# Reordering of the first batch's prologue across four engines: weight loads, work-bank order, projections, stack loads and the next batch's x load

A Trainium2 kernel in raw Bass, reviewed for correctness before it was run.

## The reference

~~~python
import numpy as np
import jax
import jax.numpy as jnp
def _softmax(x, axis=-1):
    return jax.nn.softmax(x, axis=axis)
def _gelu(x):
    return jax.nn.gelu(x, approximate=True)
def _silu(x):
    return jax.nn.silu(x)
def _sigmoid(x):
    return jax.nn.sigmoid(x)
def _layernorm(x, axis=-1, eps=1e-05):
    m = jnp.mean(x, axis=axis, keepdims=True)
    v = jnp.var(x, axis=axis, keepdims=True)
    return (x - m) / jnp.sqrt(v + eps)
def _scatter_add(tgt, idx, src, axis=0):
    return tgt.at[idx].add(src)
def _segment_sum(src, seg, n):
    return jax.ops.segment_sum(src, seg, n)
kernel_name = 'mk_adaln_ffn_d1_seqx_r4_5651e8'
def setup_inputs(seed: int=0):
    np.random.seed(seed)
    _w = jnp.asarray
    def _rec_inputs():
        import jax
        import jax.numpy as jnp
        _rk = jax.random.key(seed)
        x = 7.22e-05 + 1 * jax.random.normal(jax.random.fold_in(_rk, 1), (8, 512, 256), jnp.float32)
        _lenS = 512 - jax.random.randint(jax.random.fold_in(_rk, 7), (8,), 0, max(1, 512 // 4) + 1, jnp.int32)
        _lenS2 = 512 - jax.random.randint(jax.random.fold_in(_rk, 8), (8,), 0, max(1, 512 // 4) + 1, jnp.int32)
        cond_2048 = 0.997298 + 0.498944 * jax.random.normal(jax.random.fold_in(_rk, 11), (8, 512), jnp.float32)
        return (x, cond_2048)
    x, cond_2048 = _rec_inputs()
    def _L0_cond_setup():
        import jax, jax.numpy as jnp
        import numpy as np
        EPS_IN = 1e-05
        EPS_DM = 1e-08
        def _dcoef(weight, style):
            return jax.lax.rsqrt(jnp.einsum('oi,bi->bo', jnp.square(weight), jnp.square(style)) + EPS_DM)
        key = jax.random.key(seed)
        ks = jax.random.split(key, 7)
        B, S, H = (8, 256, 256)
        lim = 1.0 / np.sqrt(H)
        u = lambda k, shp: jax.random.uniform(k, shp, jnp.float32, -lim, lim)
        return {'x': jax.random.normal(ks[0], (B, S, H), jnp.float32), 'q_weight': u(ks[1], (H, H)), 'k_weight': u(ks[2], (H, H)), 'v_weight': u(ks[3], (H, H)), 'w_weight': u(ks[4], (H, H)), 'u_weight': u(ks[5], (H, H)), 'styles': jax.random.normal(ks[6], (B, 2 * H), jnp.float32) * 0.5 + 1.0, 'num_heads': 16}
    _L0_cond_all = _L0_cond_setup()
    _L0_cond_in = {k: v for k, v in _L0_cond_all.items() if k in ('q_weight', 'k_weight', 'v_weight', 'w_weight', 'u_weight')}
    del _L0_cond_all
    def _L0_ffn_setup():
        import jax, jax.numpy as jnp
        import numpy as np
        INT8_MAX = 127.0
        def _absmax_scale(x, axes):
            amax = jnp.max(jnp.abs(x), axis=axes, keepdims=True)
            return jnp.maximum(amax, 1e-12) / INT8_MAX
        key = jax.random.key(seed)
        k1, k2 = jax.random.split(key)
        lhs = jax.random.normal(k1, (4, 2048, 256), dtype=jnp.float32)
        rhs = jax.random.normal(k2, (256, 256), dtype=jnp.float32)
        return {'lhs': lhs, 'rhs': rhs}
    _L0_ffn_all = _L0_ffn_setup()
    _L0_ffn_in = {k: v for k, v in _L0_ffn_all.items() if k in ('rhs',)}
    del _L0_ffn_all
    return {'x': x, 'cond_2048': cond_2048, 'L0_cond_q_weight': _L0_cond_in['q_weight'], 'L0_cond_k_weight': _L0_cond_in['k_weight'], 'L0_cond_v_weight': _L0_cond_in['v_weight'], 'L0_cond_w_weight': _L0_cond_in['w_weight'], 'L0_cond_u_weight': _L0_cond_in['u_weight'], 'L0_ffn_rhs': _L0_ffn_in['rhs']}
def reference(x, cond_2048, L0_cond_q_weight, L0_cond_k_weight, L0_cond_v_weight, L0_cond_w_weight, L0_cond_u_weight, L0_ffn_rhs):
    import jax
    import jax.numpy as jnp
    def _L0_cond_ref(x, q_weight, k_weight, v_weight, w_weight, u_weight, styles, num_heads):
        import jax, jax.numpy as jnp
        import numpy as np
        EPS_IN = 1e-05
        EPS_DM = 1e-08
        def _dcoef(weight, style):
            return jax.lax.rsqrt(jnp.einsum('oi,bi->bo', jnp.square(weight), jnp.square(style)) + EPS_DM)
        B, S, H = x.shape
        nh = num_heads
        d = H // nh
        scale = jnp.asarray(d, x.dtype) ** (-0.5)
        s1 = styles[:, :H]
        s2 = styles[:, H:]
        x = x * s1[:, None, :]
        mu = jnp.mean(x, axis=-1, keepdims=True)
        var = jnp.mean(jnp.square(x - mu), axis=-1, keepdims=True)
        x = (x - mu) * jax.lax.rsqrt(var + EPS_IN)
        q_dc = _dcoef(q_weight, s1)
        k_dc = _dcoef(k_weight, s1)
        v_dc = _dcoef(v_weight, s1)
        w_dc = _dcoef(w_weight, s2)
        u_dc = _dcoef(u_weight, s2)
        def heads(t):
            return t.reshape(B, S, nh, d).transpose(0, 2, 1, 3)
        q = heads(jnp.einsum('bsh,oh->bso', x, q_weight) * q_dc[:, None, :])
        k = heads(jnp.einsum('bsh,oh->bso', x, k_weight) * k_dc[:, None, :])
        v_flat = jnp.einsum('bsh,oh->bso', x, v_weight) * v_dc[:, None, :] * s2[:, None, :]
        skip = v_flat
        v = heads(v_flat)
        attn = jnp.einsum('bhqd,bhkd->bhqk', q, k) * scale
        attn = jax.nn.softmax(attn, axis=-1)
        out = jnp.einsum('bhqk,bhkd->bhqd', attn, v).transpose(0, 2, 1, 3).reshape(B, S, H)
        out = jnp.einsum('bsh,oh->bso', out, w_weight) * w_dc[:, None, :]
        skip = jnp.einsum('bsh,oh->bso', skip, u_weight) * u_dc[:, None, :]
        return out + skip
    def _L0_ffn_ref(lhs, rhs):
        import jax, jax.numpy as jnp
        import numpy as np
        INT8_MAX = 127.0
        def _absmax_scale(x, axes):
            amax = jnp.max(jnp.abs(x), axis=axes, keepdims=True)
            return jnp.maximum(amax, 1e-12) / INT8_MAX
        lhs_scale = _absmax_scale(lhs, (2,))
        rhs_scale = _absmax_scale(rhs, (0,))
        q_lhs = jnp.clip(jnp.round(lhs / lhs_scale), -INT8_MAX, INT8_MAX).astype(jnp.int8)
        q_rhs = jnp.clip(jnp.round(rhs / rhs_scale), -INT8_MAX, INT8_MAX).astype(jnp.int8)
        acc = jax.lax.dot_general(q_lhs, q_rhs, (((2,), (0,)), ((), ())), preferred_element_type=jnp.int32)
        return acc.astype(jnp.float32) * lhs_scale * rhs_scale
    x = x + _L0_ffn_ref(_L0_cond_ref(x, L0_cond_q_weight, L0_cond_k_weight, L0_cond_v_weight, L0_cond_w_weight, L0_cond_u_weight, cond_2048, 16), L0_ffn_rhs)
    return x
_drawn_inputs = setup_inputs
def setup_inputs(seed=0):
    import zlib
    import numpy as np
    out = dict(_drawn_inputs(seed))
    spreads = {}
    factors = {}
    for name, (base, spread) in spreads.items():
        noise = np.random.default_rng([zlib.crc32(name.encode()), seed]).standard_normal(out[name].shape)
        drawn = base * np.exp(spread * noise) if base else spread * noise
        out[name] = jnp.asarray(drawn.astype(out[name].dtype))
    for name, factor in factors.items():
        out[name] = (out[name] * factor).astype(out[name].dtype)
    return out
~~~

## The kernel before

This version passed the check below.

Parts that the change does not touch are left out, as marked.

~~~python
from contextlib import ExitStack
import concourse.bass as bass
from concourse import mybir
F32 = mybir.dt.float32
F32R = mybir.dt.float32r
BF16 = mybir.dt.bfloat16
I32 = mybir.dt.int32
ALU = mybir.AluOpType
ACT = mybir.ActivationFunctionType
AX = mybir.AxisListType
P = 128
INT8_MAX = 127.0
MAGIC = 1.5 * 2.0 ** 23
EPS_NORM, EPS_DEMOD, EPS_AMAX = 1e-5, 1e-8, 1e-12
SAFE_SCORE = 60.0
Q_PARTS = (0, 0, 1)
K_PARTS = (0, 1, 0)
PART_PRODUCTS = ((0, 0), (0, 1), (1, 0))
WQ, WK, WV, WW, WU = range(5)
class Tally:
    def __init__(self):
        self.count = 0
# ... lines 23 to 51 left out
def adaln_ffn_kernel(nc, x, cond, wq, wk, wv, ww, wu, rhs, out):
    B, S, H = x.shape
    NH, D = 16, H // 16
    KT = S // P
    HC = H // P
    G = NH // 4
    HG = P // D
    NB = len(Q_PARTS)
    BIAS = NB * D
    ROWS = BIAS + 2
    HALF = P // 2
    NP = NH // 2
    GP = NP // HC
    DV = 32
    ROUNDS = G * KT
    UNITS = 2 * ROUNDS
    SUPER = ROUNDS // 2
    RING = 3
    NW = 3
    M_USES = NH * KT + 1
    STACK = 2 * 2 * NB * 16
    SHIFT = 2 * 2 * 16
    ORDER = [("cond", 0, 0), ("sums", 0, 0), ("sums", 0, 1), ("xt", 0, 0), ("xt", 0, 1), ("rows", 0, 0), ("rows", 0, 1),
             ("fold", 0, 0), ("norms", 0, 0), ("v", 0, 0)]
    PROLOGUE_USES = len(ORDER)
    USES_BY = []
    for t in range(B):
        for fill in step_fills(t, B - 1):
            ORDER += fill
        USES_BY.append(len(ORDER))
    ORDER += ([("on", B - 1, 3), ("ot", B - 1, 0), ("ot", B - 1, 1), ("y", B - 1, 0), ("y", B - 1, 1)]
              + [("yqt", B - 1, 0), ("yqt", B - 1, 1), ("ffn", B - 1, 0), ("ffn", B - 1, 1)])
    USE = {key: n for n, key in enumerate(ORDER)}
    assert len(USE) == len(ORDER)
    zero_dram = nc.dram_tensor("zero_dram", (2, NP, S), F32).ap()
    rows_dram = nc.dram_tensor("rows_dram", (B, 3, H), F32).ap()
    ctx = ExitStack()
    with ctx:
        def sb(name, shape, dt=F32):
            return ctx.enter_context(nc.sbuf_tensor(name, shape, dt))
        def sem(name):
            return ctx.enter_context(nc.semaphore(name))
# ... lines 94 to 160 left out
        scores = ctx.enter_context(nc.psum_tensor("scores", [P, 4, S], F32))
        o_acc = ctx.enter_context(nc.psum_tensor("o_acc", [P, S], F32))
        work = ctx.enter_context(nc.psum_tensor("work", [P, NW, S], F32))
# ... lines 164 to 197 left out
        def _(sp):
            def load_x(a):
                sp.dma_start(x_sb[:, :, :], x[a].rearrange("(k p) h -> p k h", p=P)).then_inc(x_loaded, 16)
                sp.dma_start(rows[:, 0, :], cond[a, 0:H].partition_broadcast(P)).then_inc(style_loaded, 16)
            def load_rows(a):
                sp.dma_start(rows[:, 1:4, :], rows_dram[a].partition_broadcast(P)).then_inc(rows_loaded, 16)
            def load_residual(z):
                sp.dma_start(x_res[:, :, :], x[z].rearrange("(k p) h -> p k h", p=P)).then_inc(res_loaded, 16)
# ... lines 206 to 208 left out
            def zero_shift(par):
                for e in range(2):
                    sp.dma_start(q_stack[e * HALF + BIAS:e * HALF + ROWS, par, :, :].bitcast(F32), zero_dram[:, :, :]
                                 ).then_inc(zero_loaded[par], 16)
            def load_stack(a, n, part):
                g, is_k = n // 2, n % 2
                stack, which = (k_stack, K_PARTS) if is_k else (q_stack, Q_PARTS)
                wait((hi_ready, low_ready)[part], a * 4 + (n + 1))
                for j in range(NB):
                    if which[j] == part:
                        for e in range(2):
                            rows_of = slice(e * HALF + j * D, e * HALF + (j + 1) * D)
                            sp.dma_start(stack[rows_of, a % 2, g * GP:(g + 1) * GP, :].bitcast(F32),
                                         parts[e * HALF:(e + 1) * HALF, n, part, :].bitcast(F32)
                                         ).then_inc(stack_loaded[g], 16)
            def load_shift(a):
                wait(flag_ready, a + 1)
# ... lines 226 to 228 left out
                with sp.Else():
# ... lines 230 to 232 left out
                    for j in range(2):
                        for e in range(2):
                            row = e * HALF + BIAS + j
                            sp.dma_start(q_stack[row:row + 1, a % 2, :, :].bitcast(F32),
                                         shift[e * NP:(e + 1) * NP, j, :].bitcast(F32)).then_inc(shift_loaded, 16)
                sp.nop()
            first = x[0].rearrange("(k p) h -> p k h", p=P)
            sp.dma_start(x_sb[:, 0:2, :], first[:, 0:2, :]).then_inc(first_x[0], 16)
            sp.dma_start(rows[:, 0, :], cond[0, 0:H].partition_broadcast(P)).then_inc(style_loaded, 16)
            sp.dma_start(x_sb[:, 2:4, :], first[:, 2:4, :]).then_inc(first_x[1], 16)
            sp.dma_start(w_nat[WU], wu.rearrange("(c p) i -> p c i", p=P)).then_inc(w_loaded[WU], 16)
            sp.dma_start(rhs_nat, rhs.rearrange("(c p) o -> p c o", p=P)).then_inc(rhs_loaded, 16)
            sp.wait_ge(demod_rows_ready, 1)
            sp.dma_start(rows_dram[:, :, :], demod_rows[:, :, :]).then_inc(rows_stored, 16)
            sp.wait_ge(q_cleared[0], 1)
            for part in range(2):
                load_stack(0, 0, part)
            sp.wait_ge(rows_stored, 16)
            load_rows(0)
            for part in range(2):
                load_stack(0, 2, part)
            load_shift(0)
            load_x(1)
            sp.wait_ge(q_cleared[1], 1)
            sp.wait_ge(k_cleared, 2)
            sp.wait_ge(zero_stored, 16)
            for t in range(B):
                a, y = t + 1, t - 2
                if 2 <= a < B:
                    wait(exp_done, t * UNITS)
                    zero_shift(a % 2)
                if y >= 0:
                    wait(res_added, 2 * y)
                    load_residual(y)
                if a < B:
# ... lines 268 to 270 left out
                    if a + 1 < B:
                        wait(xt_ready, (a + 1) * 2)
                        load_x(a + 1)
                    for n in range(4):
# ... lines 275 to 287 left out
        def _(pool):
# ... lines 289 to 294 left out
            nc.gpsimd.memset(zero_rows, 0.0).then_inc(pool_setup, 1)
            nc.gpsimd.memset(k_stack[:, 0, :, :].bitcast(F32), 1.0).then_inc(k_cleared, 1)
            pool.wait_ge(pool_setup, 3)
            nc.gpsimd.dma_start(zero_dram.rearrange("j h t -> (j h) t"), zero_rows).then_inc(zero_stored, 16)
# ... lines 299 to 304 left out
            def demodulation():
# ... lines 306 to 308 left out
                v_cols = cols[:, :, 2:4].rearrange("p b c -> p c b")
                pool.wait_ge(inverse_ready, 1)
                nc.gpsimd.tensor_tensor(square, root, root, ALU.mult).then_inc(demod_step, 1)
                pool.wait_ge(demod_step, 1)
# ... lines 313 to 332 left out
            def square(a, n):
                pool.wait_ge(hi_ready, a * 4 + (n + 1))
                nc.gpsimd.tensor_tensor(squares[:, n, :], parts[:, n, 0, :], parts[:, n, 0, :], ALU.mult
                                        ).then_inc(squares_ready, 1)
# ... lines 337 to 348 left out
            demodulation()
            pool.wait_ge(w_loaded[WV], 16)
            scale_values(0)
            for n in range(4):
                square(0, n)
            nc.gpsimd.memset(k_stack[:, 1, :, :].bitcast(F32), 1.0).then_inc(k_cleared, 1)
            nc.gpsimd.memset(q_stack[:, 1, :, :].bitcast(F32), 0.0).then_inc(q_cleared[1], 1)
            inverse_root(1)
            pool.wait_ge(ww_ready, 1)
            for t in range(B):
                a, y = t + 1, t - 2
                if y >= 0:
                    pool.wait_ge(work_ready, USE[("y", y, 1)] + 1)
                demodulate_output(t)
                if a < B:
# ... lines 364 to 370 left out
                    store(y)
                if a + 1 < B:
                    inverse_root(a + 1)
            add_residual(B - 2)
            store(B - 2)
            add_residual(B - 1)
        @block.scalar
        def _(act):
            act.dma_start(cond_nat, cond[:, :]).then_inc(cond_loaded, 16)
            for m, w in ((WQ, wq), (WK, wk), (WV, wv), (WW, ww)):
                act.dma_start(w_nat[m], w.rearrange("(c p) i -> p c i", p=P)).then_inc(w_loaded[m], 16)
            act.wait_ge(const_ready, 2)
            nc.scalar.activation(table[:, :], ones[:, 0:1], ACT.Sqrt)
            def squared(m):
                act.wait_ge(weight_ready, m + 1)
                nc.scalar.activation(w_sq[:, m, :, :], first_bank(m).rearrange("p (c o) -> p c o", c=HC), ACT.Square
                                     ).then_inc(w_sq_ready, 1)
            def rounded(m, dst, done):
                nc.scalar.activation(dst, first_bank(m).rearrange("p (c o) -> p c o", c=HC), ACT.Copy).then_inc(done, 1)
            def roots(chunks, done):
                act.wait_ge(demod_summed, done)
                nc.scalar.activation(demod[:, chunks, :], demod_sum[:, chunks, :], ACT.Sqrt).then_inc(root_ready, 1)
            squared(WQ)
            rounded(WQ, qk_w[:, 0, WQ, :, :], split_hi)
            squared(WK)
            rounded(WK, qk_w[:, 0, WK, :, :], split_hi)
            roots(slice(0, 2 * HC), 1)
            squared(WV)
            squared(WW)
            squared(WU)
            rounded(WV, vs_w[:, 0, :, 0:H], split_hi)
            rounded(WW, ww_t[:, :, :], ww_ready)
            rounded(WU, wu_t[:, :, :], wu_ready)
            roots(slice(2 * HC, 5 * HC), 2)
            nc.scalar.activation(table[:, :], ones[:, 0:1], ACT.Exp)
            for c in range(HC):
                use = USE[("xt", 0, c)]
                act.wait_ge(work_ready, use + 1)
                nc.scalar.activation(x_t[:, 0, c, :], work[:, use % NW, :], ACT.Copy).then_inc(first_hi, 1)
            def high_part(a, n):
                if a == 0:
                    bank = scores[:, n, :]
                    act.wait_ge(first_ready, n + 1)
                    if n == 0:
                        act.wait_ge(cols_ready, 1)
                else:
                    use = USE[("k" if n % 2 else "q", a, n // 2)]
                    bank = work[:, use % NW, :]
                    act.wait_ge(work_ready, use + 1)
                    act.wait_ge(stack_loaded[n // 2], a * STACK)
                scale = cols[:, a, n // 2:n // 2 + 1] if n % 2 == 0 else 1.0
                nc.scalar.activation(parts[:, n, 0, :], bank, ACT.Copy, scale=scale).then_inc(hi_ready, 1)
            def load_first_keys(n, part):
                act.wait_ge((hi_ready, low_ready)[part], n + 1)
                act.sem_inc(spare, 1)
                for j in range(NB):
                    if K_PARTS[j] == part:
                        for e in range(2):
                            rows_of = slice(e * HALF + j * D, e * HALF + (j + 1) * D)
                            act.dma_start(k_stack[rows_of, 0, n // 2 * GP:(n // 2 + 1) * GP, :].bitcast(F32),
                                          parts[e * HALF:(e + 1) * HALF, n, part, :].bitcast(F32)
                                          ).then_inc(stack_loaded[n // 2], 16)
            def exponentials(r):
                for u in (2 * r, 2 * r + 1):
                    act.wait_ge(st_ready, u + 1)
                    if u % 2 == 0 and r >= RING:
                        act.wait_ge(pv_done, r - RING + 1)
                    pair = 2 * (u % 2)
                    nc.scalar.activation(probs[:, r % RING, pair:pair + 2, :], scores[:, pair:pair + 2, :],
                                         ACT.Exp).then_inc(exp_done, 1)
            def save_o(group):
                act.wait_ge(pv_done, KT * (group + 1))
                if group >= G:
                    act.wait_ge(work_ready, USE[("on", group // G - 1, group % G)] + 1)
                nc.scalar.activation(o_t[:, group % G, :], o_acc[:, :], ACT.Copy).then_inc(o_saved, 1)
            high_part(0, 0)
            high_part(0, 1)
            act.wait_ge(k_cleared, 1)
            load_first_keys(1, 0)
            high_part(0, 2)
            load_first_keys(1, 1)
            high_part(0, 3)
            load_first_keys(3, 0)
            use = USE[("fold", 0, 0)]
            act.wait_ge(work_ready, use + 1)
            nc.scalar.activation(vs_w[:, 0, :, H:2 * H], work[:, use % NW, :].rearrange("p (c o) -> p c o", c=HC), ACT.Copy
                                 ).then_inc(first_hi, 1)
            load_first_keys(3, 1)
            act.wait_ge(zero_stored, 16)
            act.sem_inc(spare, 1)
            for t in range(B):
                a = t + 1
                for i in range(SUPER):
                    exponentials(t * ROUNDS + 2 * i)
                    if i == 0 and t > 0:
                        save_o(t * G - 1)
                    if i in (2, 4, 6):
# ... lines 468 to 478 left out
            for kind, done in (("ot", ot_ready), ("yqt", yqt_ready)):
                for i in range(2):
                    use = USE[(kind, B - 1, i)]
                    act.wait_ge(work_ready, use + 1)
                    bank = work[:, use % NW, :].rearrange("p (c t) -> p c t", c=HC)
                    if kind == "ot":
                        nc.scalar.activation(o_t2[:, i, :, :], bank, ACT.Copy).then_inc(done, 1)
                    else:
                        nc.scalar.activation(y_qt[:, :, 2 * i * P:2 * (i + 1) * P], bank, ACT.Copy, bias=-MAGIC
                                             ).then_inc(done, 1)
        @block.vector
        def _(dve):
# ... lines 491 to 495 left out
            def ready(*key):
                use = USE[key]
                assert use == taken.count, key
                taken.count += 1
                dve.wait_ge(work_ready, use + 1)
                return work[:, use % NW, :]
            def split(hi, lo, value):
                link(nc.vector.tensor_copy(hi, value))
                link(nc.vector.tensor_tensor(lo, value, hi, ALU.subtract))
            def modulate(a):
                dve.wait_ge(x_loaded, a * 16)
                dve.wait_ge(style_loaded, a * 16 + 16)
                link(nc.vector.tensor_tensor(x_sb[:, :, :], x_sb[:, :, :],
                                             rows[:, 0, :].unsqueeze(1).broadcast_to([P, KT, H]), ALU.mult))
            def measure():
                for k in range(KT):
                    last = nc.vector.bn_stats(stats[:, k, :], x_sb[:, k, :])
# ... lines 513 to 524 left out
            def features(a, c):
                split(x_t[:, 0, c, :], x_t[:, 1, c, :], ready("xt", a, c))
                dve.sem_inc(work_freed, 1)
                dve.sem_inc(xt_ready, 1)
            def low_part(a, n):
                g = n // 2
                bank = scores[:, n, :] if a == 0 else ready("k" if n % 2 else "q", a, g)
                dve.wait_ge(hi_ready, a * 4 + (n + 1))
                if n % 2:
                    nc.vector.tensor_tensor(parts[:, n, 1, :], bank, parts[:, n, 0, :], ALU.subtract
                                            ).then_inc(low_ready, 1)
                else:
                    nc.vector.scalar_tensor_tensor(parts[:, n, 1, :], bank, cols[:, a, g:g + 1],
                                                   parts[:, n, 0, :], ALU.mult, ALU.subtract
                                                   ).then_inc(low_ready, 1)
                if a > 0:
                    dve.wait_ge(low_ready, a * 4 + (n + 1))
                    dve.sem_inc(work_freed, 1)
            def skip_matrix(a):
# ... lines 544 to 547 left out
            def v_and_skip(b, k):
# ... lines 549 to 556 left out
                dve.sem_inc(work_freed, 1)
            def largest_norms(a):
                dve.wait_ge(norms_summed, a + 1)
                nc.vector.reduce_max(norm_max[:, :], work[:, USE[("norms", a, 0)] % NW, :], AX.X
# ... lines 561 to 573 left out
            def row_shift(a):
# ... lines 575 to 579 left out
                with dve.Else():
                    for k in range(KT):
                        for h in range(NH):
                            n = k * NH + h
                            dve.wait_ge(m_ready, a * M_USES + (n + 1))
                            nc.vector.reduce_max(row_max[:, k, h:h + 1], work[:, n % NW, :], AX.X).then_inc(m_freed, 1)
                    dve.wait_ge(m_ready, a * M_USES + M_USES)
                    m_t = work[0:NH, 0, :]
# ... lines 588 to 639 left out
            def right_features():
# ... lines 641 to 643 left out
                link(nc.vector.tensor_scalar(rhs_scale[:, :], rhs_amax[:, :], EPS_AMAX, 1.0 / INT8_MAX,
                                             ALU.max, ALU.mult))
                link(nc.vector.reciprocal(rhs_inv[:, :], rhs_scale[:, :]))
                for c in range(HC):
                    link(nc.vector.tensor_scalar(rhs_t[:, c, :], rhs_t[:, c, :], rhs_inv[:, c:c + 1], -INT8_MAX,
                                                 ALU.mult, ALU.max))
                link(nc.vector.tensor_scalar(rhs_t[:, :, :], rhs_t[:, :, :], INT8_MAX, MAGIC, ALU.min, ALU.add))
                for c in range(HC):
                    last = nc.vector.tensor_scalar(rhs_diag[:, c, :], ident[:, :], rhs_scale[:, c:c + 1], None, ALU.mult)
                last.then_inc(rhs_ready, 1)
            def right_integers():
                nc.vector.tensor_scalar(rhs_q[:, :, :], ready("rhs", 0, 1).rearrange("p (c o) -> p c o", c=HC), MAGIC,
                                        None, ALU.subtract).then_inc(work_freed, 1)
            def right_scales():
                nc.vector.tensor_copy(rhs_scale_row[:, :], ready("rhs", 0, 2)[:, 0:H]).then_inc(work_freed, 1)
            nc.vector.memset(q_stack[:, 0, :, :].bitcast(F32), 0.0).then_inc(q_cleared[0], 1)
            link(nc.vector.memset(head_ones[:, :], 0.0))
            dve.wait_ge(const_ready, 2)
            with nc.allow_low_precision("sums of zeros and one 1"):
                link(nc.vector.tensor_reduce(head_ones[:, 0:HG].rearrange("p (e r) -> p e r", e=2),
                                             ident[:, :].rearrange("p (e d r) -> p e r d", e=2, d=D), AX.X, ALU.add))
            link(nc.vector.tensor_copy(cond_t[:, :, :], ready("cond", 0, 0)[:, 0:2 * HC * B].rearrange(
                "p (c b) -> p c b", b=B)))
            dve.sem_inc(work_freed, 1)
            nc.vector.tensor_tensor(cond_sq[:, :, :], cond_t[:, :, :], cond_t[:, :, :], ALU.mult).then_inc(cond_ready, 1)
            def rest(m, hi, lo, done):
                dve.wait_ge(split_hi, done)
                nc.vector.tensor_tensor(lo, first_bank(m).rearrange("p (c o) -> p c o", c=HC), hi, ALU.subtract
                                        ).then_inc(split_done, 1)
            def sums(i, chunks):
                n = chunks.stop - chunks.start
                link(nc.vector.tensor_scalar(demod_sum[:, chunks, :],
                                             ready("sums", 0, i)[:, 0:n * B].rearrange("p (c b) -> p c b", b=B),
                                             EPS_DEMOD, None, ALU.add))
                dve.sem_inc(work_freed, 1)
# ... lines 679 to 681 left out
            for i in range(2):
                two = slice(2 * i, 2 * i + 2)
                dve.wait_ge(first_x[i], 16)
                link(nc.vector.tensor_tensor(x_sb[:, two, :], x_sb[:, two, :],
                                             rows[:, 0, :].unsqueeze(1).broadcast_to([P, 2, H]), ALU.mult))
                for k in (2 * i, 2 * i + 1):
                    last = nc.vector.bn_stats(stats[:, k, :], x_sb[:, k, :])
            link(last)
            for k in range(KT):
                last = nc.vector.bn_aggr(mv[:, k, :], stats[:, k, :])
            link(last)
            nc.vector.tensor_scalar(var_eps[:, :], mv[:, :, 1], EPS_NORM, None, ALU.add).then_inc(var_ready, 1)
            rest(WQ, qk_w[:, 0, WQ, :, :], qk_w[:, 1, WQ, :, :], 1)
            sums(0, qk_chunks)
            rest(WK, qk_w[:, 0, WK, :, :], qk_w[:, 1, WK, :, :], 2)
            normalise_x(0)
            root, square = demod[:, qk_chunks, :], demod_t[:, qk_chunks, :]
            dve.wait_ge(root_ready, 1)
            link(nc.vector.reciprocal(root, root))
            link(nc.vector.tensor_tensor(square, root, root, ALU.mult))
            link(nc.vector.tensor_tensor(square, square, demod_sum[:, qk_chunks, :], ALU.mult))
            link(nc.vector.tensor_scalar(square, square, -0.5, 1.5, ALU.mult, ALU.add))
            link(nc.vector.tensor_tensor(root, root, square, ALU.mult))
            nc.vector.scalar_tensor_tensor(cols[:, :, 0:2].rearrange("p b c -> p c b"), demod[:, 0:HC, :], float(D) ** -0.5,
                                           demod[:, HC:2 * HC, :], ALU.mult, ALU.mult).then_inc(cols_ready, 1)
            sums(1, other_chunks)
            rest(WV, vs_w[:, 0, :, 0:H], vs_w[:, 1, :, 0:H], 3)
            dve.wait_ge(root_ready, 2)
            nc.vector.reciprocal(demod[:, other_chunks, :], demod[:, other_chunks, :]).then_inc(inverse_ready, 1)
            for c in range(HC):
                bank = ready("xt", 0, c)
                dve.wait_ge(first_hi, c + 1)
                link(nc.vector.tensor_tensor(x_t[:, 1, c, :], bank, x_t[:, 0, c, :], ALU.subtract))
                dve.sem_inc(work_freed, 1)
                dve.sem_inc(xt_ready, 1)
            link(nc.vector.tensor_copy(demod_rows[:, 0:2, :],
                                       ready("rows", 0, 0)[0:B, :].rearrange("b (m o) -> b m o", m=2)))
            dve.sem_inc(work_freed, 1)
            link(nc.vector.tensor_copy(demod_rows[:, 2, :], ready("rows", 0, 1)[0:B, 0:H]))
            dve.sem_inc(work_freed, 1)
            dve.sem_inc(demod_rows_ready, 1)
            dve.wait_ge(cols_ready, 1)
            low_part(0, 0)
            low_part(0, 1)
            low_part(0, 2)
            low_part(0, 3)
            bank = ready("fold", 0, 0).rearrange("p (c o) -> p c o", c=HC)
            dve.wait_ge(first_hi, HC + 1)
            link(nc.vector.tensor_tensor(vs_w[:, 1, :, H:2 * H], bank, vs_w[:, 0, :, H:2 * H], ALU.subtract))
            dve.sem_inc(work_freed, 1)
            dve.sem_inc(fold_ready, 1)
            largest_norms(0)
            bound_flag(0)
            v_and_skip(0, 0)
            row_shift(0)
            modulate(1)
            measure()
            normalise_x(1)
            for t in range(B):
                a, z, y = t + 1, t - 1, t - 2
                v_and_skip(t, 1)
                v_and_skip(t, 2)
                if z >= 0:
                    normalise(z, 3)
                v_and_skip(t, 3)
                if t == B - 1:
# ... lines 748 to 817 left out
        def _(pe):
            def transpose(dst, src, rows=P):
                return nc.tensor.transpose(dst, src, ident[0:rows, 0:rows])
            def claim(*key):
                use = USE[key]
                if use >= NW:
                    pe.wait_ge(work_freed, use - NW + 1)
                return work[:, use % NW, :]
            def scores_of(r):
# ... lines 827 to 831 left out
                if r % (ROUNDS // HC) == 0:
                    pe.wait_ge(stack_loaded[r % ROUNDS // (ROUNDS // HC)], t * STACK + STACK)
                for u in (2 * r, 2 * r + 1):
                    if u >= 2:
# ... lines 836 to 842 left out
            def values_of(r):
# ... lines 844 to 852 left out
                last.then_inc(pv_done, 1)
            def x_transposed(a, c):
                if c == 0:
                    pe.wait_ge(xn_ready, a + 1)
                bank = claim("xt", a, c)
                for k in range(KT):
                    last = transpose(bank[:, k * P:(k + 1) * P], x_sb[:, k, c * P:(c + 1) * P])
                last.then_inc(work_ready, 1)
            def projected(kind, a, g):
                if kind == "q" and g == 0:
                    pe.wait_ge(xt_ready, a * 2 + 2)
                m = WQ if kind == "q" else WK
                if a == 0:
# ... lines 866 to 874 left out
            def skip_matrix(a):
                pe.wait_ge(wvs_ready, a + 1)
                if a == 0:
                    pe.wait_ge(wu_ready, 1)
                bank = claim("fold", a, 0)
                for hc in range(HC):
                    for c in range(HC):
                        last = nc.tensor.matmul(bank[:, hc * H:(hc + 1) * H], wv_scaled[:, c, hc * P:(hc + 1) * P],
                                                wu_t[:, c, :], start=(c == 0), stop=(c == HC - 1))
                last.then_inc(work_ready, 1)
            def values(b, k):
                if k == 0:
# ... lines 887 to 890 left out
                for n, (lhs, right) in enumerate(operands):
                    last = nc.tensor.matmul(bank, lhs, right, start=(n == 0), stop=(n == len(operands) - 1))
                last.then_inc(work_ready, 1)
            def norms(a):
                pe.wait_ge(squares_ready, a * 4 + 4)
# ... lines 896 to 900 left out
            def norms_transposed(a):
                pe.wait_ge(norms_ready, a + 1)
                bank = work[:, USE[("norms", a, 0)] % NW, :]
                transpose(bank[0:1, 0:P], norm_max[:, :]).then_inc(work_ready, 1)
            def row_maxima(a, uses_done):
                pe.wait_ge(flag_ready, a + 1)
# ... lines 907 to 910 left out
                with pe.Else():
                    pe.wait_ge(work_freed, uses_done)
                    for g in range(HC):
                        pe.wait_ge(stack_loaded[g], a * STACK + STACK)
                    for k in range(KT):
                        for h in range(NH):
                            n = k * NH + h
                            if n >= NW:
                                pe.wait_ge(m_freed, a * M_USES + (n - NW + 1))
                            rows_of = slice(h // NP * HALF, h // NP * HALF + BIAS)
                            nc.tensor.matmul(work[:, n % NW, :], q_stack[rows_of, a % 2, h % NP, k * P:(k + 1) * P],
# ... lines 922 to 929 left out
            def to_natural(z, g):
                pe.wait_ge(o_saved, z * G + g + 1)
                bank = claim("on", z, g)
                for q in range(KT):
                    last = transpose(bank[:, q * P:(q + 1) * P], o_t[:, g, q * P:(q + 1) * P])
                last.then_inc(work_ready, 1)
            def transpose_pair(bank, src, i):
                for c in range(HC):
                    for k in range(2):
                        last = transpose(bank[:, (2 * c + k) * P:(2 * c + k + 1) * P],
                                         src[:, 2 * i + k, c * P:(c + 1) * P])
                last.then_inc(work_ready, 1)
            def to_features(z, i):
                pe.wait_ge(on_ready, z * G + G)
                transpose_pair(claim("ot", z, i), o_nat, i)
            def output(z, i):
# ... lines 946 to 949 left out
                for k in range(2):
                    for c in range(HC):
                        last = nc.tensor.matmul(bank[:, k * H:(k + 1) * H], o_t2[:, i, c, k * P:(k + 1) * P],
                                                w_demod[:, z % 2, c, :], start=(c == 0), stop=(c == HC - 1))
                last.then_inc(work_ready, 1)
            def quantised_transposed(z, i):
                pe.wait_ge(yq_ready, z * 2 + (i + 1))
                transpose_pair(claim("yqt", z, i), y_q, i)
            def int_product(z, i):
                pe.wait_ge(yqt_ready, z * 2 + (i + 1))
                bank = claim("ffn", z, i)
                for k in range(2):
                    tok = slice((2 * i + k) * P, (2 * i + k + 1) * P)
                    for c in range(HC):
                        last = nc.tensor.matmul(bank[:, k * H:(k + 1) * H], y_qt[:, c, tok], rhs_q[:, c, :],
                                                start=(c == 0), stop=(c == HC - 1))
                last.then_inc(work_ready, 1)
            def right_features():
                pe.wait_ge(rhs_loaded, 16)
                bank = claim("rhs", 0, 0)
                for kc in range(HC):
                    for c in range(HC):
                        last = transpose(bank[:, c * H + kc * P:c * H + (kc + 1) * P],
                                         rhs_nat[:, kc, c * P:(c + 1) * P])
                last.then_inc(work_ready, 1)
            def right_integers():
                pe.wait_ge(rhs_ready, 1)
                bank = claim("rhs", 0, 1)
                for c in range(HC):
                    for kc in range(HC):
                        last = transpose(bank[:, kc * H + c * P:kc * H + (c + 1) * P],
                                         rhs_t[:, c, kc * P:(kc + 1) * P])
                last.then_inc(work_ready, 1)
            def right_scales():
                bank = claim("rhs", 0, 2)
                for c in range(HC):
                    last = nc.tensor.matmul(bank[:, c * P:(c + 1) * P], ones[:, :], rhs_diag[:, c, :],
                                            start=True, stop=True)
                last.then_inc(work_ready, 1)
            def fill(t, i):
                a, z, y = t + 1, t - 1, t - 2
# ... lines 991 to 1052 left out
                else:
# ... lines 1054 to 1056 left out
                    else:
# ... lines 1058 to 1064 left out
                        row_maxima(a, USES_BY[t])
            def keep_clock(bank, n):
                for _ in range(n):
                    nc.tensor.matmul(bank[:, 0:P], ones[:, :], ident[:, :], start=True, stop=True)
            pe.wait_ge(const_ready, 2)
            keep_clock(work[:, NW - 1, :], 8)
            pe.wait_ge(cond_loaded, 16)
            bank = claim("cond", 0, 0)
            for c in range(2 * HC):
                last = transpose(bank[:, c * B:(c + 1) * B], cond_nat[:, c * P:(c + 1) * P], rows=B)
            last.then_inc(work_ready, 1)
            def transposed(m):
                pe.wait_ge(w_loaded[m], 16)
                for oc in range(HC):
                    for c in range(HC):
                        dst = first_bank(m)[:, c * H + oc * P:c * H + (oc + 1) * P]
                        if m in (WQ, WK):
                            dst = dst.rearrange("p (e d r) -> p r e d", e=2, d=D)
                        last = transpose(dst, w_nat[m][:, oc, c * P:(c + 1) * P])
                last.then_inc(weight_ready, 1)
            def summed(bank, m, at):
                pe.wait_ge(w_sq_ready, m + 1)
                style = 0 if m <= WV else HC
                for g in range(HC):
                    for c in range(HC):
# ... lines 1090 to 1092 left out
                return last
            transposed(WQ)
            transposed(WK)
            pe.wait_ge(cond_ready, 1)
            bank = claim("sums", 0, 0)
            summed(bank, WQ, 0)
            summed(bank, WK, 1).then_inc(work_ready, 1)
            transposed(WV)
            transposed(WW)
            transposed(WU)
            bank = claim("sums", 0, 1)
            summed(bank, WV, 0)
            summed(bank, WW, 1)
            summed(bank, WU, 2).then_inc(work_ready, 1)
            keep_clock(claim("xt", 0, 0), 8)
            x_transposed(0, 0)
            x_transposed(0, 1)
            pe.wait_ge(demod_ready, 1)
            for n, ms in enumerate(((WV, WW), (WU,))):
                bank = claim("rows", 0, n)
                for i, m in enumerate(ms):
                    for g in range(HC):
                        last = transpose(bank[0:B, i * H + g * P:i * H + (g + 1) * P], demod[:, m * HC + g, :])
                last.then_inc(work_ready, 1)
            projected("q", 0, 0)
            projected("k", 0, 0)
            projected("q", 0, 1)
            projected("k", 0, 1)
            skip_matrix(0)
            norms(0)
            norms_transposed(0)
            values(0, 0)
            row_maxima(0, PROLOGUE_USES)
            for t in range(B):
                for i in range(SUPER):
# ... lines 1128 to 1146 left out
_INS = ['x', 'cond_2048', 'L0_cond_q_weight', 'L0_cond_k_weight', 'L0_cond_v_weight', 'L0_cond_w_weight',
        'L0_cond_u_weight', 'L0_ffn_rhs']
def kernel(**inputs):
# ... lines 1150 to 1155 left out
    for name in _INS:
        a = _np.ascontiguousarray(inputs[name])
        arrays[f"in_{name}_dram"] = a
        args.append(nc.dram_tensor(f"in_{name}_dram", a.shape, _mybir.dt.from_np(a.dtype), kind="ExternalInput").ap())
    shape = inputs['x'].shape
    o = nc.dram_tensor("out_0_dram", shape, _mybir.dt.float32, kind="ExternalOutput").ap()
# ... lines 1162 to 1165 left out
~~~

## The change

The change shortens the start-up before the main loop. The first batch's x transposes move ahead of the v/w/u demodulation sums, its first q/k projections move ahead of the `demod_ready` wait and the row transposes, and the v, w and u weight loads go to the SP queue behind the q/k weights. Low key parts for batch 0 are loaded from SP, while the scalar engine loads only high parts, so it no longer waits on the vector engine there. The next batch's x is fetched as soon as the first batch is transposed, and rounding of the u and w weights moves behind the second root, off the critical path.

~~~diff
--- before.py
+++ after.py
@@ -70,9 +70,9 @@
     NW = 3
     M_USES = NH * KT + 1
     STACK = 2 * 2 * NB * 16
     SHIFT = 2 * 2 * 16
-    ORDER = [("cond", 0, 0), ("sums", 0, 0), ("sums", 0, 1), ("xt", 0, 0), ("xt", 0, 1), ("rows", 0, 0), ("rows", 0, 1),
+    ORDER = [("cond", 0, 0), ("sums", 0, 0), ("xt", 0, 0), ("xt", 0, 1), ("sums", 0, 1), ("rows", 0, 0), ("rows", 0, 1),
              ("fold", 0, 0), ("norms", 0, 0), ("v", 0, 0)]
     PROLOGUE_USES = len(ORDER)
     USES_BY = []
     for t in range(B):
@@ -239,21 +239,28 @@
             first = x[0].rearrange("(k p) h -> p k h", p=P)
             sp.dma_start(x_sb[:, 0:2, :], first[:, 0:2, :]).then_inc(first_x[0], 16)
             sp.dma_start(rows[:, 0, :], cond[0, 0:H].partition_broadcast(P)).then_inc(style_loaded, 16)
             sp.dma_start(x_sb[:, 2:4, :], first[:, 2:4, :]).then_inc(first_x[1], 16)
-            sp.dma_start(w_nat[WU], wu.rearrange("(c p) i -> p c i", p=P)).then_inc(w_loaded[WU], 16)
+            sp.wait_ge(w_loaded[WK], 16)
+            sp.wait_ge(first_x[0], 16)
+            for m, w in ((WV, wv), (WW, ww), (WU, wu)):
+                sp.dma_start(w_nat[m], w.rearrange("(c p) i -> p c i", p=P)).then_inc(w_loaded[m], 16)
             sp.dma_start(rhs_nat, rhs.rearrange("(c p) o -> p c o", p=P)).then_inc(rhs_loaded, 16)
+            sp.wait_ge(xt_ready, 2)
+            load_x(1)
+            sp.wait_ge(q_cleared[0], 1)
+            load_stack(0, 0, 0)
+            load_stack(0, 0, 1)
             sp.wait_ge(demod_rows_ready, 1)
             sp.dma_start(rows_dram[:, :, :], demod_rows[:, :, :]).then_inc(rows_stored, 16)
-            sp.wait_ge(q_cleared[0], 1)
-            for part in range(2):
-                load_stack(0, 0, part)
+            sp.wait_ge(k_cleared, 1)
+            load_stack(0, 1, 1)
+            load_stack(0, 2, 0)
             sp.wait_ge(rows_stored, 16)
             load_rows(0)
-            for part in range(2):
-                load_stack(0, 2, part)
+            load_stack(0, 2, 1)
             load_shift(0)
-            load_x(1)
+            load_stack(0, 3, 1)
             sp.wait_ge(q_cleared[1], 1)
             sp.wait_ge(k_cleared, 2)
             sp.wait_ge(zero_stored, 16)
             for t in range(B):
@@ -376,9 +383,9 @@
             add_residual(B - 1)
         @block.scalar
         def _(act):
             act.dma_start(cond_nat, cond[:, :]).then_inc(cond_loaded, 16)
-            for m, w in ((WQ, wq), (WK, wk), (WV, wv), (WW, ww)):
+            for m, w in ((WQ, wq), (WK, wk)):
                 act.dma_start(w_nat[m], w.rearrange("(c p) i -> p c i", p=P)).then_inc(w_loaded[m], 16)
             act.wait_ge(const_ready, 2)
             nc.scalar.activation(table[:, :], ones[:, 0:1], ACT.Sqrt)
             def squared(m):
@@ -389,25 +396,27 @@
                 nc.scalar.activation(dst, first_bank(m).rearrange("p (c o) -> p c o", c=HC), ACT.Copy).then_inc(done, 1)
             def roots(chunks, done):
                 act.wait_ge(demod_summed, done)
                 nc.scalar.activation(demod[:, chunks, :], demod_sum[:, chunks, :], ACT.Sqrt).then_inc(root_ready, 1)
+            def first_features(c):
+                use = USE[("xt", 0, c)]
+                act.wait_ge(work_ready, use + 1)
+                nc.scalar.activation(x_t[:, 0, c, :], work[:, use % NW, :], ACT.Copy).then_inc(first_hi, 1)
             squared(WQ)
+            squared(WK)
             rounded(WQ, qk_w[:, 0, WQ, :, :], split_hi)
-            squared(WK)
             rounded(WK, qk_w[:, 0, WK, :, :], split_hi)
             roots(slice(0, 2 * HC), 1)
             squared(WV)
             squared(WW)
             squared(WU)
             rounded(WV, vs_w[:, 0, :, 0:H], split_hi)
+            first_features(0)
+            first_features(1)
+            roots(slice(2 * HC, 5 * HC), 2)
+            rounded(WU, wu_t[:, :, :], wu_ready)
             rounded(WW, ww_t[:, :, :], ww_ready)
-            rounded(WU, wu_t[:, :, :], wu_ready)
-            roots(slice(2 * HC, 5 * HC), 2)
             nc.scalar.activation(table[:, :], ones[:, 0:1], ACT.Exp)
-            for c in range(HC):
-                use = USE[("xt", 0, c)]
-                act.wait_ge(work_ready, use + 1)
-                nc.scalar.activation(x_t[:, 0, c, :], work[:, use % NW, :], ACT.Copy).then_inc(first_hi, 1)
             def high_part(a, n):
                 if a == 0:
                     bank = scores[:, n, :]
                     act.wait_ge(first_ready, n + 1)
@@ -419,18 +428,13 @@
                     act.wait_ge(work_ready, use + 1)
                     act.wait_ge(stack_loaded[n // 2], a * STACK)
                 scale = cols[:, a, n // 2:n // 2 + 1] if n % 2 == 0 else 1.0
                 nc.scalar.activation(parts[:, n, 0, :], bank, ACT.Copy, scale=scale).then_inc(hi_ready, 1)
-            def load_first_keys(n, part):
-                act.wait_ge((hi_ready, low_ready)[part], n + 1)
-                act.sem_inc(spare, 1)
-                for j in range(NB):
-                    if K_PARTS[j] == part:
-                        for e in range(2):
-                            rows_of = slice(e * HALF + j * D, e * HALF + (j + 1) * D)
-                            act.dma_start(k_stack[rows_of, 0, n // 2 * GP:(n // 2 + 1) * GP, :].bitcast(F32),
-                                          parts[e * HALF:(e + 1) * HALF, n, part, :].bitcast(F32)
-                                          ).then_inc(stack_loaded[n // 2], 16)
+            def load_first_keys(n, j):
+                for e in range(2):
+                    rows_of = slice(e * HALF + j * D, e * HALF + (j + 1) * D)
+                    act.dma_start(k_stack[rows_of, 0, n // 2 * GP:(n // 2 + 1) * GP, :].bitcast(F32),
+                                  parts[e * HALF:(e + 1) * HALF, n, 0, :].bitcast(F32)).then_inc(stack_loaded[n // 2], 16)
             def exponentials(r):
                 for u in (2 * r, 2 * r + 1):
                     act.wait_ge(st_ready, u + 1)
                     if u % 2 == 0 and r >= RING:
@@ -444,19 +448,23 @@
                     act.wait_ge(work_ready, USE[("on", group // G - 1, group % G)] + 1)
                 nc.scalar.activation(o_t[:, group % G, :], o_acc[:, :], ACT.Copy).then_inc(o_saved, 1)
             high_part(0, 0)
             high_part(0, 1)
+            act.wait_ge(hi_ready, 2)
             act.wait_ge(k_cleared, 1)
+            act.sem_inc(spare, 1)
             load_first_keys(1, 0)
             high_part(0, 2)
-            load_first_keys(1, 1)
+            load_first_keys(1, 2)
             high_part(0, 3)
-            load_first_keys(3, 0)
             use = USE[("fold", 0, 0)]
             act.wait_ge(work_ready, use + 1)
             nc.scalar.activation(vs_w[:, 0, :, H:2 * H], work[:, use % NW, :].rearrange("p (c o) -> p c o", c=HC), ACT.Copy
                                  ).then_inc(first_hi, 1)
-            load_first_keys(3, 1)
+            act.wait_ge(hi_ready, 4)
+            act.sem_inc(spare, 1)
+            load_first_keys(3, 0)
+            load_first_keys(3, 2)
             act.wait_ge(zero_stored, 16)
             act.sem_inc(spare, 1)
             for t in range(B):
                 a = t + 1
@@ -655,14 +663,14 @@
                 nc.vector.tensor_scalar(rhs_q[:, :, :], ready("rhs", 0, 1).rearrange("p (c o) -> p c o", c=HC), MAGIC,
                                         None, ALU.subtract).then_inc(work_freed, 1)
             def right_scales():
                 nc.vector.tensor_copy(rhs_scale_row[:, :], ready("rhs", 0, 2)[:, 0:H]).then_inc(work_freed, 1)
-            nc.vector.memset(q_stack[:, 0, :, :].bitcast(F32), 0.0).then_inc(q_cleared[0], 1)
             link(nc.vector.memset(head_ones[:, :], 0.0))
             dve.wait_ge(const_ready, 2)
             with nc.allow_low_precision("sums of zeros and one 1"):
                 link(nc.vector.tensor_reduce(head_ones[:, 0:HG].rearrange("p (e r) -> p e r", e=2),
                                              ident[:, :].rearrange("p (e d r) -> p e r d", e=2, d=D), AX.X, ALU.add))
+            nc.vector.memset(q_stack[:, 0, :, :].bitcast(F32), 0.0).then_inc(q_cleared[0], 1)
             link(nc.vector.tensor_copy(cond_t[:, :, :], ready("cond", 0, 0)[:, 0:2 * HC * B].rearrange(
                 "p (c b) -> p c b", b=B)))
             dve.sem_inc(work_freed, 1)
             nc.vector.tensor_tensor(cond_sq[:, :, :], cond_t[:, :, :], cond_t[:, :, :], ALU.mult).then_inc(cond_ready, 1)
@@ -690,11 +698,10 @@
             for k in range(KT):
                 last = nc.vector.bn_aggr(mv[:, k, :], stats[:, k, :])
             link(last)
             nc.vector.tensor_scalar(var_eps[:, :], mv[:, :, 1], EPS_NORM, None, ALU.add).then_inc(var_ready, 1)
+            sums(0, qk_chunks)
             rest(WQ, qk_w[:, 0, WQ, :, :], qk_w[:, 1, WQ, :, :], 1)
-            sums(0, qk_chunks)
-            rest(WK, qk_w[:, 0, WK, :, :], qk_w[:, 1, WK, :, :], 2)
             normalise_x(0)
             root, square = demod[:, qk_chunks, :], demod_t[:, qk_chunks, :]
             dve.wait_ge(root_ready, 1)
             link(nc.vector.reciprocal(root, root))
@@ -703,40 +710,41 @@
             link(nc.vector.tensor_scalar(square, square, -0.5, 1.5, ALU.mult, ALU.add))
             link(nc.vector.tensor_tensor(root, root, square, ALU.mult))
             nc.vector.scalar_tensor_tensor(cols[:, :, 0:2].rearrange("p b c -> p c b"), demod[:, 0:HC, :], float(D) ** -0.5,
                                            demod[:, HC:2 * HC, :], ALU.mult, ALU.mult).then_inc(cols_ready, 1)
+            rest(WK, qk_w[:, 0, WK, :, :], qk_w[:, 1, WK, :, :], 2)
+            for c in range(HC):
+                bank = ready("xt", 0, c)
+                dve.wait_ge(first_hi, c + 1)
+                link(nc.vector.tensor_tensor(x_t[:, 1, c, :], bank, x_t[:, 0, c, :], ALU.subtract))
+                dve.sem_inc(work_freed, 1)
+                dve.sem_inc(xt_ready, 1)
             sums(1, other_chunks)
             rest(WV, vs_w[:, 0, :, 0:H], vs_w[:, 1, :, 0:H], 3)
             dve.wait_ge(root_ready, 2)
             nc.vector.reciprocal(demod[:, other_chunks, :], demod[:, other_chunks, :]).then_inc(inverse_ready, 1)
-            for c in range(HC):
-                bank = ready("xt", 0, c)
-                dve.wait_ge(first_hi, c + 1)
-                link(nc.vector.tensor_tensor(x_t[:, 1, c, :], bank, x_t[:, 0, c, :], ALU.subtract))
-                dve.sem_inc(work_freed, 1)
-                dve.sem_inc(xt_ready, 1)
+            dve.wait_ge(cols_ready, 1)
+            low_part(0, 0)
+            low_part(0, 1)
             link(nc.vector.tensor_copy(demod_rows[:, 0:2, :],
                                        ready("rows", 0, 0)[0:B, :].rearrange("b (m o) -> b m o", m=2)))
             dve.sem_inc(work_freed, 1)
             link(nc.vector.tensor_copy(demod_rows[:, 2, :], ready("rows", 0, 1)[0:B, 0:H]))
             dve.sem_inc(work_freed, 1)
             dve.sem_inc(demod_rows_ready, 1)
-            dve.wait_ge(cols_ready, 1)
-            low_part(0, 0)
-            low_part(0, 1)
             low_part(0, 2)
             low_part(0, 3)
+            largest_norms(0)
             bank = ready("fold", 0, 0).rearrange("p (c o) -> p c o", c=HC)
             dve.wait_ge(first_hi, HC + 1)
             link(nc.vector.tensor_tensor(vs_w[:, 1, :, H:2 * H], bank, vs_w[:, 0, :, H:2 * H], ALU.subtract))
             dve.sem_inc(work_freed, 1)
             dve.sem_inc(fold_ready, 1)
-            largest_norms(0)
             bound_flag(0)
+            modulate(1)
+            measure()
             v_and_skip(0, 0)
             row_shift(0)
-            modulate(1)
-            measure()
             normalise_x(1)
             for t in range(B):
                 a, z, y = t + 1, t - 1, t - 2
                 v_and_skip(t, 1)
@@ -1072,8 +1080,9 @@
             bank = claim("cond", 0, 0)
             for c in range(2 * HC):
                 last = transpose(bank[:, c * B:(c + 1) * B], cond_nat[:, c * P:(c + 1) * P], rows=B)
             last.then_inc(work_ready, 1)
+            keep_clock(work[:, NW - 1, :], 8)
             def transposed(m):
                 pe.wait_ge(w_loaded[m], 16)
                 for oc in range(HC):
                     for c in range(HC):
@@ -1099,24 +1108,23 @@
             summed(bank, WK, 1).then_inc(work_ready, 1)
             transposed(WV)
             transposed(WW)
             transposed(WU)
+            x_transposed(0, 0)
+            x_transposed(0, 1)
             bank = claim("sums", 0, 1)
             summed(bank, WV, 0)
             summed(bank, WW, 1)
             summed(bank, WU, 2).then_inc(work_ready, 1)
-            keep_clock(claim("xt", 0, 0), 8)
-            x_transposed(0, 0)
-            x_transposed(0, 1)
+            projected("q", 0, 0)
+            projected("k", 0, 0)
             pe.wait_ge(demod_ready, 1)
             for n, ms in enumerate(((WV, WW), (WU,))):
                 bank = claim("rows", 0, n)
                 for i, m in enumerate(ms):
                     for g in range(HC):
                         last = transpose(bank[0:B, i * H + g * P:i * H + (g + 1) * P], demod[:, m * HC + g, :])
                 last.then_inc(work_ready, 1)
-            projected("q", 0, 0)
-            projected("k", 0, 0)
             projected("q", 0, 1)
             projected("k", 0, 1)
             skip_matrix(0)
             norms(0)
~~~

## The check

The check is the build for the chip, then a run in the instruction-level simulator with its race detector on. The run must end, and the outputs must be finite and agree with the reference within bounds. The ways it can end:

A. it passes
B. a data race: two accesses to the same memory (SBUF, PSUM or DRAM) that nothing orders, a PSUM bank conflict among them
C. a semaphore race: a wait that different increments can meet, or an increment or clear that is not ordered with a wait and can change what the wait sees
D. deadlock or hang: instructions wait on each other for ever, whether the build finds the cycle, the simulator stops, or the run times out
E. NaN or inf turns up in an output or on the way
F. wrong values: finite, but they differ from the reference by more than the check allows
G. a read of memory that was never written or still holds another tile's data, or an access out of bounds
H. the build refuses the kernel: no space, an operand or instruction that the hardware rules do not allow, or a check of the builder such as low-precision accumulation
I. the chip stops the program with an error

## The review, before the run

**Work banks.** The new ORDER gives cond 0, sums0 1, xt0 2, xt1 3, sums1 4, rows0 5, rows1 6, fold 7, norms 8, v 9. PE issues in that order. DVE takes them in that order too: `largest_norms(0)` moves ahead of fold, but in the lines shown it indexes the bank without `ready`. Claims need `work_freed` 1 (xt1), 2 (sums1), 3 and 4 (rows), 5 (fold), 6 (norms) and 7 (v). DVE frees each without needing the claimant. The extra `keep_clock` writes bank 2 before xt0, on the same engine. Safe.

**x_sb and rows[:, 0].** `load_x(1)` now follows `sp.wait_ge(xt_ready, 2)`. Both transposes have then been read back by DVE, and the style row was last read in DVE's inline modulation. This is the rule the main loop already uses. `modulate(1)` waits `x_loaded` 16 and `style_loaded` 32. Safe.

**stack_loaded.** Group 0 gets q 4+2 DMAs from SP, k j=0 and j=2 from ACT (4), and k j=1 from SP (2). That is 12 × 16 = 192 = STACK, and group 1 is the same. SP waits `k_cleared` before its key load, and ACT waits `hi_ready` 2 and 4. Batch 1 cannot add early, because `high_part` waits `a * STACK`. Safe.

**Hang.** SP reaches the v/w/u loads after wk and the first x half, and neither depends on SP's later work. DVE, ACT, Pool and PE close no cycle on the normal path.

There is a latent one. `load_stack(0, 3, 1)` now follows `load_shift(0)`. On the unsafe path, `row_maxima` waits `stack_loaded[1]` at 192 while SP appears to wait for the shift. The Cauchy bound for this data is about 10 to 20, well under SAFE_SCORE 60, so that branch should not run.

**Weight banks reused as projection banks.** This deserves the least trust. The five transposed weights sit in `first_bank(m)`. `scores` (4), `o_acc` (1) and `work` (3) fill all eight banks, and `work` is in rotation, so `first_bank` must be the four scores banks plus o_acc, most naturally WW in `scores[:, 3]`. Batch 0's projections then overwrite `scores[:, n]`.

- Banks 0 and 1: `rest(WQ)` and `rest(WK)` precede the DVE xt loop, so `xt_ready` 2 covers them.
- Bank 2: `rounded(WV)`, then `rest(WV)`, then `inverse_ready`, then `demod_ready`. Covered.
- o_acc: PE waits `wu_ready` in `skip_matrix`. Covered.
- Bank 3: ACT still reads it in `rounded(WW, ww_t[:, :, :], ww_ready)`.

In the old code that read came before `roots(slice(2 * HC, 5 * HC), 2)`. PE's `pe.wait_ge(demod_ready, 1)` therefore implied it through `root_ready`, `inverse_ready` and Pool.

Now ACT runs `roots(...)`, then `rounded(WU)`, then `rounded(WW)`. When PE passes `demod_ready`, it knows ACT only as far as the roots. The rows claims need `work_freed` 3 and 4, both from the xt loop, so they add nothing. PE then issues `projected("q", 0, 1)` and `projected("k", 0, 1)`, and the latter writes `scores[:, 3]`.

The only visible wait on `ww_ready` is Pool's. PE's `wu_ready` wait comes after the projection, and `rounded(WU)` no longer follows `rounded(WW)`. The hidden part of `projected` probably waits `split_done`, which is incremented only for WQ, WK and WV. Putting WU ahead of WW also suggests that no explicit PE wait on `ww_ready` exists.

In time, two 512-column ACT copies (about 0.6 µs each) probably end before Pool's chain, the row transposes and the previous projection. The values may well come out right, but a happens-before detector will report the PE write against the ACT read. A swapped WW/WU mapping would leave the same hole for `rounded(WU)`.

**Other.** The later overwrite of `scores[:, 2:4]` by the score matmuls is still covered, because `norms_ready` follows `low_part(0, 3)`. `demod_rows` still orders store before load through `rows_stored`. Arithmetic, shapes and dtypes are unchanged.

Chances: A 18%, B 69%, C 3%, D 5%, E 1%, F 2%, G 1%, H 1%, I 0%.

Forecast: B

## The result

The version failed with a data race.

~~~text
PsumBankConflict: PSUM bank conflict (core 0): PE WRITE(scores) and the earlier Activation READ(scores) both use PSUM bank 3, partitions 0-31, and nothing orders them: the earlier instruction is Activation instruction #18 and engine PE is only synchronized with Activation instructions through #16. Two engines may not access one 2048-byte PSUM bank within the same 32-partition quadrant at the same time, reads included and whether or not their bytes overlap (here partitions 0-127 on Activation and 0-127 on PE): the bank is one single-ported RAM per partition and the hardware does not arbitrate. On trn2 the NEFF runs to completion and NRT reports TRAINIUM_NC_ERROR_TYPE_PSUM_COLLISION (NRT_EXEC_COMPLETED_WITH_ERR, code 1004), a colliding read can return corrupted data and a colliding Activation or DVE write is mostly dropped; measured for every pairing of a PE write, an Activation read or write and a DVE read or write in one block, clean across quadrants and across banks. Order the two with a semaphore wait, or put them on different banks. (neuron-cc's scheduler fences such pairs, in a pass concourse does not run; Tile serializes the accesses to each PSUM bank.)
Prior Instruction I-952 : ACT Activation out=[dt.float32@ww_t_set:[[512, 128], [1, 512]]] in=[dt.float32@scores_set+1536:[[2048, 128], [1, 512]], 0, 1, 0] func=ActivationFunctionType.Copy  update:S[ww_ready]++1
Current Instruction I-4654 :  PE Matmult wait:S[split_done]>=2 out=[dt.float32@scores_set+1536:[[2048, 128], [1, 512]]] in=[dt.float32r@x_t_set:[[2048, 128], [1, 512]], dt.float32r@qk_w_set+640:[[2048, 128], [1, 128]]] start_tensor_calc=True stop_tensor_calc=False tile_size=(128, 128) tile_position=(0, 0) 
~~~

## The repair

A later version passed the same check. Against the failing version:

~~~diff
--- before.py
+++ after.py
@@ -866,18 +866,21 @@
                 for k in range(KT):
                     last = transpose(bank[:, k * P:(k + 1) * P], x_sb[:, k, c * P:(c + 1) * P])
                 last.then_inc(work_ready, 1)
             def projected(kind, a, g):
                 if kind == "q" and g == 0:
                     pe.wait_ge(xt_ready, a * 2 + 2)
                 m = WQ if kind == "q" else WK
                 if a == 0:
                     pe.wait_ge(split_done, m + 1)
+                    if g == 1:
+                        pe.wait_ge(split_done, 3)
+                        pe.wait_ge(ww_ready, 1)
                     bank, done = scores[:, 2 * g + m, :], first_ready
                 else:
                     bank, done = claim(kind, a, g), work_ready
                 operands = [(qk_w[:, i, m, c, g * P:(g + 1) * P], x_t[:, j, c, :])
                             for c in range(HC) for i, j in PART_PRODUCTS]
                 for n, (lhs, right) in enumerate(operands):
                     last = nc.tensor.matmul(bank, lhs, right, start=(n == 0), stop=(n == len(operands) - 1))
                 last.then_inc(done, 1)
             def skip_matrix(a):
~~~

## Why

**The fault.** On the scalar engine the change moved the second root ahead of the copy of the transposed w weight:

`roots(slice(2 * HC, 5 * HC), 2)`
`rounded(WU, wu_t[:, :, :], wu_ready)`
`rounded(WW, ww_t[:, :, :], ww_ready)`

Before the change, `rounded(WW, ...)` and `rounded(WU, ...)` came first and `roots(...)` came last.

`rounded(WW, ...)` reads `first_bank(WW)`. The message shows that this is `scores_set+1536`, which is bank 3. `projected("k", 0, 1)` later writes its result into `scores[:, 2 * g + m, :]`, and 2·1 + 1 = 3 is the same bank.

**Reading the message.** The current instruction's stationary operand is `qk_w_set+640`. The offset is 512 for WK plus 128 for g = 1. With `start_tensor_calc=True`, this is the first matmul of `projected("k", 0, 1)`. Its wait is `split_done>=2`, which is `m + 1`. Of the three `rest` calls, that wait covers `rest(WQ)` and `rest(WK)`, and both stand ahead of DVE's wait for the second root.

The tool's instruction numbers fit a count of DMAs and activations, without waits:
- #1 to #3 are the cond, wq and wk loads, and #4 is the Sqrt table activation.
- #5 and #6 are `squared` for WQ and WK, #7 and #8 are `rounded` for the same two, and #9 is the first `roots`.
- #10 to #12 are `squared` for WV, WW and WU, and #13 is `rounded(WV)`.
- #14 and #15 are the two `first_features`.
- #16 is the second `roots`, #17 is `rounded(WU)` and #18 is `rounded(WW)`.

So PE knows ACT only through the second `roots`. It gets that through `root_ready`, DVE's `inverse_ready`, the Pool chain and `pe.wait_ge(demod_ready, 1)`. Part of the Pool chain is not printed, but the tool's "#16" agrees with it.

In the old order the same chain covered the read of bank 3, because `rounded(WW)` stood before the root. No wait on that chain was deleted. An instruction was moved past every point that ordered it: in the old code the two x-transpose copies that raise `first_hi` also stood behind `rounded(WW)`, and PE waits for them through `xt_ready`. In the new code they stand ahead of it. The two `wu_ready` and `ww_ready` increments still happened, but PE did not wait for `ww_ready` before this write.

**The repair.** The line that removes the fault is `pe.wait_ge(ww_ready, 1)` under `if g == 1`. `ww_ready` is raised once, by the completion of the conflicting read. PE waits for it ahead of `projected("q", 0, 1)`, and so also ahead of `projected("k", 0, 1)`. This orders the real read before the real write, so it is a cure and not a silenced check.

It adds no cycle. ACT reaches `rounded(WW)` after `demod_summed` 2, which depends on PE's `summed(bank, WU, 2)`, issued earlier in PE's program.

`pe.wait_ge(split_done, 3)` concerns `rest(WV)` and, if the banks follow the weight order, bank 2. It did not remove this conflict. `rest(WV)` comes before `inverse_ready` on DVE, so PE already had that order. The tool named bank 3 and raised nothing for the earlier write of bank 2. The line makes an inherited order explicit.

Restoring `rounded(WW)` ahead of the second `roots` would be another small repair. It was not run.

**Not settled.** The run stopped at its first conflict, so it does not show whether the failing version's values were right. The passing run shows that no other fault in this change stopped the check. The ACT copy and the matmul might never overlap in time, and nothing printed measures that.

## On a chip

It could do harm, because nothing in the code keeps the ACT read and the PE write apart. The Trainium skill's PSUM page says the hardware does not arbitrate such a pair: it raises `PSUM_COLLISION` (status 1004) and the reader mostly gets wrong data, which here would spoil `ww_t`. Whether the two really meet depends on timing not shown, since the Pool chain, the row transposes and an earlier projection come between the root and the write.

## The review in hindsight

The review forecast B and named the pair that the tool reported. The deciding step was to ask what `demod_ready` had implied about ACT before the change and what it implies afterwards: "it knows ACT only as far as the roots". The message states the same thing as "through #16".

It did not mention that `xt_ready` had given the same order in the old code. It closed two alternatives. It counted `work_freed` 3 and 4 to the xt loop, and it found that PE's `wu_ready` wait comes only in `skip_matrix`. Its guesses about left-out lines, that WW sits in `scores[:, 3]` and that `projected` waits on `split_done`, were marked as inferences, and the message confirmed both.

Its estimate that the copies probably end in time did not sway the forecast, because the detector asks for an order. No run shown settles the latent wait between `load_stack(0, 3, 1)` and `row_maxima` on the unsafe path.

## What to carry to other kernels

When instructions are reordered on one engine, list what each semaphore increment used to imply about everything ahead of it, and check every consumer that relied on that implication. A PSUM bank that changes owner needs an order after its last accesses. A wait on the last reader itself, here `ww_ready`, does not depend on which neighbour happens to follow it, as the old order did. Do the count per bank: name the last access on each engine, then find the line by which the next writer learns that it finished. A likely gap in time does not count as an order for the race detector.
